# Perceiver stack with pooled context, attention, delta-rule and expert layers

A Trainium2 kernel in raw Bass, and a series of changes to it. Each change is traced through the code, then its result is given.

The kernel works through 16 tiles of 128 rows as two streams `u` in eight rounds, each engine running its own `Fori` loop inside one `nc.Block()`. The sync engine loads `xin[u]`, `segi[u]` and `CT[u]` ahead and stores `XN[u]`. The tensor engine writes the four banks of `PS[u]`, and the vector, scalar and pool engines do the pooling, norms, softmax, gates and residual adds, with most intermediates in views of `BIG[u]` and `MID[u]`. Order between engines comes from explicit semaphores, and the counts of the compute steps follow `nth(i, u, k, n)`, so a step done n times per tile reaches 2·n·i after i rounds. A round ends when the vector engine writes its sixth residual add into `XN[u]` and the sync engine stores it.

## The inputs

The reference program's inputs, by name, type and shape:

~~~text
x: float32 [64, 32, 256]
ctx_2048: float32 [64, 257, 256]
itok_BxS_0_1023: int32 [64, 32]
L0_xattn_decay: float32 []
L0_xattn_W_in: float32 [256, 256]
L0_xattn_b_in: float32 [256]
L0_xattn_W_out: float32 [256, 256]
L0_xattn_b_out: float32 [256]
L0_xattn_gamma: float32 [256]
L0_xattn_beta: float32 [256]
L0_attn_Wq: float32 [256, 256]
L0_attn_Wk: float32 [256, 256]
L0_attn_Wv: float32 [256, 256]
L0_attn_Wo: float32 [256, 256]
L0_ffn_w1: float32 [682, 256]
L0_ffn_w3: float32 [682, 256]
L0_ffn_w2: float32 [256, 682]
L1_xattn_W_kvc: float32 [256, 64]
L1_xattn_W_dq: float32 [256, 96]
L1_xattn_W_uq: float32 [96, 2048]
L1_xattn_W_qr: float32 [96, 1024]
L1_xattn_W_uk: float32 [64, 2048]
L1_xattn_W_kr: float32 [64, 64]
L1_xattn_W_uv: float32 [64, 2048]
L1_xattn_W_o: float32 [2048, 256]
L1_attn_Wq: float32 [192, 256]
L1_attn_Wk: float32 [192, 256]
L1_attn_Wv: float32 [192, 256]
L1_attn_Wo: float32 [256, 192]
L1_attn_Wb: float32 [6, 256]
L1_attn_Wa: float32 [6, 256]
L1_attn_Wg: float32 [192, 256]
L1_attn_conv_q: float32 [192, 4]
L1_attn_conv_k: float32 [192, 4]
L1_attn_conv_v: float32 [192, 4]
L1_attn_o_norm_w: float32 [32]
L1_attn_A_log: float32 [6]
L1_attn_dt_bias: float32 [6]
L1_ffn_Wg: float32 [8, 256]
L1_ffn_W1: float32 [8, 176, 256]
L1_ffn_W2: float32 [8, 176, 256]
L1_ffn_W3: float32 [8, 256, 176]
~~~

## The kernel

This version passes the check below. Parts that the changes do not touch are left out, as marked.

~~~python
from contextlib import ExitStack
from types import SimpleNamespace
import numpy as np
import concourse.bass as bass
from concourse import mybir
B, S, D, T = 64, 32, 256, 257
P = 128
BT = P // S
TILES = B // BT
STREAMS = 2
ROUNDS = TILES // STREAMS
DC = D // P
EPS = 1e-5
L0_HEAD = 8
FF, FFC = 682, 6
FFT = FF - (FFC - 1) * P
XH, HD, KVC, QC, R = 16, 128, 64, 96, 64
LOOKBACK = 8
NEG = -1e30
SH, SD = 6, 32
SV = SH * SD
CK = 4
QKVC = 5
NE, EH = 8, 176
MH = NE * EH
MHC = MH // P
HALF = MH // 2
STEPS = BT * 2
LEVELS = [2, 4, 8, 16]
# ... lines 30 to 34 left out
CONST = {}
# ... lines 36 to 39 left out
NCONST = _at
# ... lines 41 to 45 left out
    def put(name, v):
        a, b = CONST[name]
        t[:v.shape[0], a:b] = v
# ... lines 49 to 59 left out
    def angles(pos):
        a = pos.astype(np.float32)[:, None] * inv[None, :].astype(np.float32)
        return np.cos(a).astype(np.float32), np.sin(a).astype(np.float32)
# ... lines 63 to 80 left out
SEMS = """
ld_const ld_x0 ld_xs prep_pool ld_f0 ld_a0 ld_xw ld_s ld_m ternary kleft_ps pool_terms residual segf ln_var
ln_rstd seg8 good_lo good_both maskb kleft krope1 krope kleft1 kleft2 qr2 qrope qkvn rn gates gl dexp dts atp
abd pmp pbd onorm orn prep_ps binrep prep_act biasrep absum q_scaled ln_x lnT_ps pooledrep residual_ps lnT
vT_ps vT s0_ps e0 at_ps at av_ps attn0 f_ps ffn kleftT_ps qc_ps qc kleftT q_ps qT_ps s_ps qT e pT_ps pT oT o_ps
oc oT_ps cv_ps gb_ps dec_ps cv_u nat_ps kqT_ps kqT gram_ps t2inv lz_ps lz xbd lt_ps apply_ps applied uu onT_ps
# ... lines 87 to 89 left out
def perceiver_kernel(nc, x, ctxT, itok, consts, w, out):
    f32, bf16, i32, u32 = mybir.dt.float32, mybir.dt.bfloat16, mybir.dt.int32, mybir.dt.uint32
    ALU, ACT, AX = mybir.AluOpType, mybir.ActivationFunctionType, mybir.AxisListType
    MUL, ADD, SUB = ALU.mult, ALU.add, ALU.subtract
    U = range(STREAMS)
    ctx = ExitStack()
    with ctx:
        def sb(name, shape, dt=f32):
            return ctx.enter_context(nc.sbuf_tensor(name, shape, dt))
        C = sb("C", [P, NCONST])
# ... lines 100 to 102 left out
        beta = sb("beta", [P, D])
        coef = sb("coef", [P, T])
        Wqk0 = sb("Wqk0", [P, DC, 2 * D])
        Wv0 = sb("Wv0", [P, DC, D])
# ... lines 107 to 110 left out
        WQ = sb("WQ", [QC, XH, P])
        WK = sb("WK", [P, DC, P])
        WVO = sb("WVO", [P, XH // 2, D])
# ... lines 114 to 124 left out
        spread = sb("spread", [P, BT, P], bf16)
        mhalf = sb("mhalf", [P, 2 * SH])
        small = sb("small", [P, 16])
        def const(name, rows=P):
            a, b = CONST[name]
            return C[0:rows, a:b]
        ident = const("ident")
        BIG = [sb(f"big{u}", [P, 4640]) for u in U]
        MID = [sb(f"mid{u}", [P, 2432]) for u in U]
        xin = [sb(f"xin{u}", [P, D]) for u in U]
        X = [sb(f"X{u}", [P, D]) for u in U]
        XN = [sb(f"XN{u}", [P, D]) for u in U]
        XNT = [sb(f"XNT{u}", [P, DC, P]) for u in U]
        CT = [sb(f"CT{u}", [P, DC, BT, T]) for u in U]
# ... lines 139 to 143 left out
        ve = [sb(f"ve{u}", [P, 2]) for u in U]
        pooled = [sb(f"pooled{u}", [P, DC * BT]) for u in U]
        stat = [sb(f"stat{u}", [P, 64]) for u in U]
        oidx = [sb(f"oidx{u}", [P, NE], u32) for u in U]
        kltmp = [sb(f"kltmp{u}", [BT, R]) for u in U]
        KL = [sb(f"KL{u}", [BT, P + R]) for u in U]
        def view(t, a, *dims):
            n = 1
            for d in dims:
                n *= d
            v = t[:, a:a + n]
            if len(dims) == 2:
                return v.rearrange("p (a b) -> p a b", a=dims[0])
            if len(dims) == 3:
                return v.rearrange("p (a b c) -> p a b c", a=dims[0], b=dims[1])
            return v
        KR = [view(MID[u], 0, BT * 2, P) for u in U]
        KT = [view(MID[u], 1024, BT, T) for u in U]
        VL = [view(MID[u], 2052, BT, KVC) for u in U]
        KRtmp = [sb(f"krt{u}", [P, 2, BT * 2, R]) for u in U]
        good = [sb(f"good{u}", [P, 2, T]) for u in U]
        crep = [view(BIG[u], 1024, DC, BT, S) for u in U]
        prod = [view(BIG[u], 1280, DC * BT, T) for u in U]
        ytmp = [view(BIG[u], 3400, D) for u in U]
        QK0 = [view(BIG[u], 4096, 2 * D) for u in U]
        VT0 = [XN[u][:].rearrange("p (a b) -> p a b", a=DC) for u in U]
        E0 = [view(BIG[u], 0, BT * DC, D) for u in U]
        AT0 = [view(BIG[u], 2048, BT * DC, D) for u in U]
        AV0 = [view(BIG[u], 0, DC, P) for u in U]
        FT = [view(BIG[u], 0, 2, FFC * P // 2) for u in U]
        FU = [view(BIG[u], 768, 2, FFC * P // 2) for u in U]
        FG = [view(BIG[u], 1536, FFC, P) for u in U]
        QR = [view(BIG[u], 0, XH, P) for u in U]
        QT = [view(BIG[u], 2568, BT, XH * S) for u in U]
        QCT = [BIG[u][0:QC, 2048:2048 + P] for u in U]
        QRt = [view(BIG[u], 2568, XH, R) for u in U]
        OT = [view(BIG[u], 0, XH // 2, P) for u in U]
        PT = [view(BIG[u], 1024, 4, P) for u in U]
        EX = [[view(BIG[u], 1536 + 514 * k, 2, T) for k in range(2)] for u in U]
        OC = [[XN[u][:, k * P:(k + 1) * P] for k in range(2)] for u in U]
        CX = [BIG[u][:, 0:QKVC * BT * (S + CK - 1)].rearrange("p (c b s) -> p c b s", c=QKVC, b=BT) for u in U]
        CY = [view(BIG[u], 700, QKVC, P) for u in U]
        CTH = [view(BIG[u], 1340, QKVC, P) for u in U]
        SQ = [view(BIG[u], 1980, 2 * SH, SD) for u in U]
        QKVN = [view(BIG[u], 2364, 3 * SH, SD) for u in U]
        KQT = [view(BIG[u], 3840, 6, P) for u in U]
        ABD = {m: [view(BIG[u], 768 * k, SH, P) for u in U] for k, m in enumerate(LEVELS)}
        XBD = [view(BIG[u], 3072, SH, P) for u in U]
        PBD = [view(BIG[u], 3840, SH, P) for u in U]
        NAT = [view(MID[u], 0, 3 * SH + 6, SD) for u in U]
        BV = [view(MID[u], 576, SH, SD) for u in U]
        GS = [view(MID[u], 768, SH, SD) for u in U]
        DTI = [view(MID[u], 960, SH, S) for u in U]
        DTS = [view(MID[u], 1152, SH, S) for u in U]
        ATP = [view(MID[u], 1344, SH, S) for u in U]
        PMP = [view(MID[u], 1536, SH, S) for u in U]
        TP = [view(MID[u], 1728, SH, S) for u in U]
        XP = [view(MID[u], 1920, SH, S) for u in U]
        ZP = [view(MID[u], 2112, SH, S) for u in U]
        GL = ATP
        DEX = PMP
        WV = [view(MID[u], 0, SH, SD) for u in U]
        RV = [view(MID[u], 192, SH, SD) for u in U]
        UU = [view(MID[u], 384, SH, SD) for u in U]
        ON = [view(MID[u], 1728, SH, SD) for u in U]
        OSQ = [view(MID[u], 1920, SH, SD) for u in U]
        ONT = [view(MID[u], 0, 2, P) for u in U]
        GB = [view(BIG[u], 2940, SV + 2 * SH) for u in U]
        GTH = [view(BIG[u], 3144, SV + 2 * SH) for u in U]
        MT = [view(BIG[u], 0, 2, HALF // 2) for u in U]
        MU = [view(BIG[u], HALF, 2, HALF // 2) for u in U]
        MG = [view(BIG[u], 2 * HALF, MH) for u in U]
        GT = [view(MID[u], 0, MHC, P) for u in U]
# ... lines 217 to 230 left out
        Wkr = MID[1][0:KVC, 256:256 + R]
        quant = [view(CT[u][:].rearrange("p a b c -> p (a b c)"), 0, 1536) for u in U]
        PS = [ctx.enter_context(nc.psum_tensor(f"ps{u}", [P, 4, 512], f32)) for u in U]
        s = SimpleNamespace(**{n: ctx.enter_context(nc.semaphore(n)) for n in SEMS})
        ld_xin = [ctx.enter_context(nc.semaphore(f"ld_xin{u}")) for u in U]
        ld_ctx = [ctx.enter_context(nc.semaphore(f"ld_ctx{u}")) for u in U]
        ld_seg = [ctx.enter_context(nc.semaphore(f"ld_seg{u}")) for u in U]
        stored = [ctx.enter_context(nc.semaphore(f"stored{u}")) for u in U]
        x_v = x.rearrange("(t p) d -> t p d", p=P)
        out_v = out.rearrange("(t p) d -> t p d", p=P)
        itok_v = itok.rearrange("(t p) o -> t p o", p=P)
        def nth(i, u, k=0, n=1):
            return 2 * n * i + 2 * k + u + 1
        def wait_apart(eng, *pairs):
            pairs = [(sem, eng.snap(eng.to_reg(value))) for sem, value in pairs]
            eng.wait_ge(s.ld_const, 16)
            for sem, value in pairs:
                eng.wait_ge(sem, value)
        LNS = 7
        block = ctx.enter_context(nc.Block())
        @block.sync
        def _(sp):
            def load(t, u):
                sp.dma_start(xin[u][:], x_v[bass.ds(t, 1)].rearrange("a p d -> (a p) d")).then_inc(ld_xin[u], 16)
                sp.dma_start(segi[u][:], itok_v[bass.ds(t, 1)].rearrange("a p d -> (a p) d")).then_inc(ld_seg[u], 16)
            def load_ctx(t, u):
                for c in range(DC):
                    sp.dma_start(CT[u][:, c], ctxT[c * P:(c + 1) * P, bass.ds(t * BT, BT), :]).then_inc(ld_ctx[u], 16)
            for u in U:
                sp.sem_inc(stored[u], 16)
            sp.dma_start(C[:], consts).then_inc(s.ld_const, 16)
            for src, dst in ((w.W_in, Win_n), (w.W_outT, WoutT), (w.Wqk0, Wqk0[:])):
                sp.dma_start(dst, src.rearrange("(c p) n -> p c n", p=P)).then_inc(s.ld_x0, 16)
            sp.dma_start(binc, w.b_in).then_inc(s.ld_x0, 16)
            for dst, src in ((boutrep, w.b_out), (gamma[:], w.gamma), (beta[:], w.beta), (small[:, 0:1], w.decay),
                             (dtb[:], w.dt_bias), (small[:, 8:8 + SH], w.A_log), (onw[:], w.o_norm)):
                sp.dma_start(dst, src.to_broadcast([P, src.shape[1]])).then_inc(s.ld_x0, 16)
            for dst, src in ((WuqT, w.W_uqT), (WukT, w.W_ukT), (WuvT, w.W_uvT), (Wo_x, w.W_o)):
                sp.dma_start(dst, src.rearrange("(h p) n -> p h n", p=HD)).then_inc(s.ld_xs, 16)
            sp.dma_start(Wqr, w.W_qr.rearrange("p (h r) -> p h r", h=XH)).then_inc(s.ld_xs, 16)
            sp.dma_start(WkvcT, w.W_kvcT).then_inc(s.ld_xs, 16)
            sp.dma_start(Wkr, w.W_kr).then_inc(s.ld_xs, 16)
            sp.dma_start(WK[:, :, 0:KVC], w.W_kvc.rearrange("(c p) n -> p c n", p=P)).then_inc(s.ld_xs, 16)
            sp.wait_ge(s.prep_pool, 1)
            for k, src in enumerate((w.w1T, w.w3T)):
                sp.dma_start(W13[:, k, :, 0:FF], src.rearrange("(c p) n -> p c n", p=P)).then_inc(s.ld_f0, 16)
            sp.dma_start(W2[:, 0:FFC - 1], w.w2T[0:(FFC - 1) * P].rearrange("(c p) n -> p c n", p=P)).then_inc(s.ld_f0, 16)
            sp.dma_start(W2[0:FFT, FFC - 1], w.w2T[(FFC - 1) * P:FF]).then_inc(s.ld_f0, 16)
            for u in U:
                load(u, u)
            for src, dst in ((w.Wv0, Wv0), (w.Wo0, Wo0)):
                sp.dma_start(dst[:], src.rearrange("(c p) n -> p c n", p=P)).then_inc(s.ld_a0, 16)
            sp.dma_start(Wdq[:], w.W_dq.rearrange("(c p) n -> p c n", p=P)).then_inc(s.ld_xw, 16)
            for src, dst in ((w.Wqkv1, Wqkv), (w.Wgba, Wgba)):
                sp.dma_start(dst[:], src.rearrange("(c p) n -> p c n", p=P)).then_inc(s.ld_s, 16)
            sp.dma_start(convw[:], w.conv.rearrange("(c p) n -> p c n", p=P)).then_inc(s.ld_s, 16)
            sp.dma_start(Wo1[:, 0], w.WoT1[0:P]).then_inc(s.ld_s, 16)
            sp.dma_start(Wo1[SV - P:P, 1], w.WoT1[P:SV]).then_inc(s.ld_s, 16)
            for src, dst in ((w.WgT, Wr), (w.W1T, W1m), (w.W2T, W2m), (w.W3T, W3m)):
                sp.dma_start(dst[:], src.rearrange("(c p) n -> p c n", p=P)).then_inc(s.ld_m, 16)
            sp.wait_ge(s.ternary, 3)
            for u in U:
                load_ctx(u, u)
            with sp.Fori(0, ROUNDS - 1) as i:
                for u in U:
                    sp.wait_ge(s.kleft_ps, nth(i, u))
                    sp.wait_ge(s.pool_terms, nth(i, u))
                    load_ctx(2 * i + (2 + u), u)
                for u in U:
                    sp.wait_ge(s.residual, nth(i, u, 0, 6))
                    sp.wait_ge(s.segf, nth(i, u))
                    load(2 * i + (2 + u), u)
                for u in U:
                    sp.wait_ge(s.residual, nth(i, u, 5, 6))
                    sp.dma_start(out_v[bass.ds(2 * i + u, 1)].rearrange("a p d -> (a p) d"),
                                 XN[u][:]).then_inc(stored[u], 16)
            for u in U:
                sp.wait_ge(s.residual, nth(ROUNDS - 1, u, 5, 6))
                sp.dma_start(out_v[2 * (ROUNDS - 1) + u], XN[u][:]).then_inc(stored[u], 16)
            for u in U:
                sp.wait_ge(stored[u], 16 * (ROUNDS + 1))
        @block.gpsimd
        def _(pool):
            pool.memset(W13[:, :, :, FF:FFC * P], 0.0)
            pool.memset(W2[:, FFC - 1], 0.0).then_inc(s.prep_pool, 1)
            pool.memset(mhalf[:], -0.5).then_inc(s.prep_pool, 1)
            pool.wait_ge(s.ld_const, 16)
            pool.tensor_copy(spread[:], const("spread").rearrange("p (b q) -> p b q", b=BT)).then_inc(s.prep_pool, 1)
            pool.wait_ge(s.prep_pool, 2)
            with pool.Fori(0, ROUNDS) as i:
                def rstd(k):
                    for u in U:
                        pool.wait_ge(s.ln_var, nth(i, u, k, LNS))
                        pool.tensor_tensor(ve[u][:, 1:2], ve[u][:, 0:1], mhalf[:, 0:1], ALU.pow).then_inc(s.ln_rstd, 1)
                rstd(0)
                rstd(1)
                rstd(2)
                for u in U:
                    wait_apart(pool, (ld_seg[u], 16 * i + 16))
                    pool.tensor_copy(seg[u][:, 0:1], segi[u][:]).then_inc(s.segf, 1)
                    wait_apart(pool, (s.segf, nth(i, u)))
                    pool.tensor_scalar(seg[u][:, 1:2], seg[u][:, 0:1], float(-LOOKBACK), None, ADD).then_inc(s.seg8, 1)
                    pool.tensor_scalar(good[u][:, 0], const("key"), seg[u][:, 0:1], None, ALU.is_le)
# ... lines 334 to 345 left out
                        pool.tensor_tensor(t1[:, :, 0:R // 2], kb[:, :, KVC + R // 2:P],
                                           const("knsin").rearrange("p (c d) -> p c d", c=2), MUL)
                        last = pool.tensor_tensor(t1[:, :, R // 2:R], kb[:, :, KVC:KVC + R // 2],
                                                  const("ksin").rearrange("p (c d) -> p c d", c=2), MUL)
                    last.then_inc(s.krope1, 1)
                    pool.wait_ge(s.krope1, nth(i, u))
                    pool.tensor_tensor(KR[u][:, :, KVC:P], KRtmp[u][:, 0], KRtmp[u][:, 1], ADD).then_inc(s.krope, 1)
                for u in U:
                    pool.wait_ge(s.kleft, nth(i, u))
                    pool.tensor_tensor(KL[u][:, P:P + R], KL[u][:, KVC:P], const("lcos", BT), MUL)
                    pool.tensor_tensor(kltmp[u][:, 0:R // 2], KL[u][:, KVC + R // 2:P], const("lnsin", BT), MUL)
                    pool.tensor_tensor(kltmp[u][:, R // 2:R], KL[u][:, KVC:KVC + R // 2], const("lsin", BT),
                                       MUL).then_inc(s.kleft1, 1)
                    pool.wait_ge(s.kleft1, nth(i, u))
                    pool.tensor_tensor(KL[u][:, KVC:P], KL[u][:, P:P + R], kltmp[u][:], ADD).then_inc(s.kleft2, 1)
                rstd(3)
                rstd(4)
                for u in U:
                    pool.wait_ge(s.qr2, nth(i, u))
                    pool.tensor_tensor(QR[u][:, :, KVC:P], QR[u][:, :, KVC:P], QRt[u], ADD).then_inc(s.qrope, 1)
                rstd(5)
                for u in U:
                    pool.wait_ge(s.gates, nth(i, u, 3, 7))
                    pool.tensor_tensor(GL[u], const("incl").unsqueeze(1).to_broadcast([P, SH, S]),
                                       stat[u][:, 36:42].unsqueeze(2).to_broadcast([P, SH, S]), MUL).then_inc(s.gl, 1)
                for u in U:
                    pool.wait_ge(s.dexp, nth(i, u))
                    pool.tensor_tensor(DTI[u], DEX[u], const("incl").unsqueeze(1).to_broadcast([P, SH, S]),
                                       MUL)
                    pool.tensor_tensor(DTS[u], DEX[u], const("strict").unsqueeze(1).to_broadcast([P, SH, S]),
                                       MUL).then_inc(s.dts, 1)
                for u in U:
                    pool.wait_ge(s.qkvn, nth(i, u, 1, 4))
                    pool.tensor_tensor(stat[u][:, 12:24], stat[u][:, 0:12], mhalf[:], ALU.pow).then_inc(s.rn, 1)
                def expand(u, dst, src, maskname, done):
                    pool.tensor_tensor(dst.rearrange("p h (b j) -> p h b j", b=BT)[:],
                                       src.unsqueeze(2).to_broadcast([P, SH, BT, S]),
                                       const(maskname).rearrange("p (b j) -> p b j", b=BT).unsqueeze(1)
                                       .to_broadcast([P, SH, BT, S]), MUL).then_inc(done, 1)
                for k, m in enumerate(LEVELS):
                    for u in U:
                        if k == 0:
                            pool.wait_ge(s.atp, nth(i, u))
                        expand(u, ABD[m][u], ATP[u], f"off{m}", s.abd)
                for u in U:
                    pool.wait_ge(s.pmp, nth(i, u))
                    expand(u, PBD[u], PMP[u], "same", s.pbd)
                for u in U:
                    pool.wait_ge(s.onorm, nth(i, u, 1, 4))
                    pool.tensor_tensor(stat[u][:, 48:54], stat[u][:, 42:48], mhalf[:, 0:SH], ALU.pow).then_inc(s.orn, 1)
                rstd(6)
        @block.tensor
        def _(pe):
            mm, tr = pe.matmul, pe.transpose
            def chunks(o, lhs, rhs, n):
                for c in range(n):
                    last = mm(o, lhs(c), rhs(c), start=c == 0, stop=c == n - 1)
                return last
# ... lines 404 to 422 left out
                q = h % 2
                last = mm(PS[0][64 * q:64 * q + KVC, h // 4, (h // 2 % 2) * D:(h // 2 % 2 + 1) * D],
                          WuvT[:, h], Wo_x[:, h], start=True, stop=True)
            last.then_inc(s.prep_ps, 1)
            pe.wait_ge(s.absum, 1)
            mm(PS[1][:, 3, 0:3], ones[:, 0:P], small[:, 1:4], start=True, stop=True).then_inc(s.prep_ps, 1)
            for sem, n in ((s.ld_a0, 2), (s.ld_xw, 1), (s.ld_s, 5), (s.ld_m, 4)):
                pe.wait_ge(sem, 16 * n)
            pe.wait_ge(s.prep_act, 5)
            pe.wait_ge(s.prep_act, 4)
            pe.wait_ge(s.q_scaled, 1)
            pe.wait_ge(s.prep_pool, 3)
            pe.wait_ge(s.ternary, 3)
            with pe.Fori(0, ROUNDS) as i:
                def norm_T(k, need):
                    for u in U:
                        pe.wait_ge(s.ln_x, nth(i, u, need, LNS))
                        for c in range(DC):
                            last = tr(PS[u][:, 3, c * P:(c + 1) * P], XN[u][:, c * P:(c + 1) * P], ident)
                        last.then_inc(s.lnT_ps, 1)
                for u in U:
                    pe.wait_ge(ld_ctx[u], 32 * i + 32)
                    for b in range(BT):
                        for tc in range(2):
                            last = chunks(PS[u][:, b // 2, (b % 2 * 2 + tc) * P:(b % 2 * 2 + tc + 1) * P],
                                          lambda c: CT[u][:, c, b, tc * P:(tc + 1) * P], lambda c: WK[:, c], DC)
                    last
                    chunks(PS[u][0:BT, 2, 0:P], lambda c: CT[u][:, c, :, T - 1], lambda c: WK[:, c],
                           DC).then_inc(s.kleft_ps, 1)
                for u in U:
                    pe.wait_ge(s.pooledrep, nth(i, u))
                    chunks(PS[u][:, 3, 0:D], lambda c: crep[u][:, c], lambda c: Wc[:, c], DC).then_inc(s.residual_ps, 1)
                norm_T(0, 2)
                for u in U:
                    pe.wait_ge(s.lnT, nth(i, u, 0, 5))
                    pe.wait_ge(s.kleft, nth(i, u))
                    pe.wait_ge(s.kleft, nth(i, u))
                    chunks(PS[u][:, 0], lambda c: XNT[u][:, c], lambda c: Wqk0[:, c], DC)
                    for f in range(DC):
                        last = chunks(PS[u][:, 1, f * P:(f + 1) * P], lambda c: Wv0[:, c, f * P:(f + 1) * P],
                                      lambda c: XNT[u][:, c], DC)
                    last.then_inc(s.vT_ps, 1)
                for u in U:
                    pe.wait_ge(s.vT, nth(i, u))
                    pe.wait_ge(s.vT, nth(i, u))
# ... lines 468 to 489 left out
                for u in U:
                    pe.wait_ge(s.attn0, nth(i, u, 3, 4))
                    chunks(PS[u][:, 1, 0:D], lambda c: AV0[u][:, c], lambda c: Wo0[:, c], DC).then_inc(s.residual_ps, 1)
                norm_T(1, 3)
                for u in U:
# ... lines 495 to 500 left out
                for u in U:
                    pe.wait_ge(s.ffn, nth(i, u, 1, 2))
                    for f in range(FFC):
                        r = P if f < FFC - 1 else FFT
                        last = mm(PS[u][:, 0, 0:D], FG[u][0:r, f], W2[0:r, f], start=f == 0, stop=f == FFC - 1)
                    last.then_inc(s.residual_ps, 1)
                for u in U:
                    pe.wait_ge(s.krope, nth(i, u))
                    pe.wait_ge(s.kleft2, nth(i, u))
                    pe.wait_ge(s.residual, nth(i, u, 2, 6))
                    for k in range(BT * 2):
                        last = tr(PS[u][:, k // 4, (k % 4) * P:(k % 4 + 1) * P], KR[u][:, k], ident)
# ... lines 513 to 534 left out
                def scores(k, u):
                    b, pb = divmod(k, 2)
                    for q in range(2):
                        o = PS[u][:, q, 0:T]
                        mm(o, spread[:, b], mask[u][:], start=True, stop=False)
                        last = mm(o, QT[u][:, b, (2 * pb + q) * P:(2 * pb + q + 1) * P], KT[u][:, b],
                                  start=False, stop=True)
                    last.then_inc(s.s_ps, 1)
# ... lines 543 to 568 left out
                for u in U:
                    pe.wait_ge(s.oT, nth(i, u, STEPS - 1, STEPS))
                    for hp in range(XH // 2):
                        last = mm(PS[u][:, 0, 0:D], OT[u][:, hp], WVO[:, hp],
                                  start=hp == 0, stop=hp == XH // 2 - 1)
                    last.then_inc(s.residual_ps, 1)
                norm_T(3, 5)
                for u in U:
# ... lines 577 to 595 left out
                for u in U:
                    pe.wait_ge(s.qkvn, nth(i, u, 3, 4))
                    nat = MID[u][:, 0:3 * SV + SV]
                    for g in range(2):
# ... lines 600 to 615 left out
                def product(u, o, stationary, moving, done):
                    for h in range(SH):
                        last = mm(o[:, h * S:(h + 1) * S], stationary[:, h], moving[:, h], start=True, stop=True)
                    last.then_inc(done, 1)
# ... lines 620 to 647 left out
                for u in U:
                    pe.wait_ge(s.onT, nth(i, u))
                    mm(PS[u][:, 3, 0:D], ONT[u][:, 0], Wo1[:, 0], start=True, stop=False)
                    mm(PS[u][:, 3, 0:D], ONT[u][SV - P:P, 1], Wo1[SV - P:P, 1], start=False,
                       stop=True).then_inc(s.residual_ps, 1)
                norm_T(4, 6)
                for u in U:
# ... lines 655 to 673 left out
                for u in U:
                    pe.wait_ge(s.gT, nth(i, u))
                    chunks(PS[u][:, 3, 0:D], lambda c: GT[u][:, c], lambda c: W3m[:, c], MHC).then_inc(s.residual_ps, 1)
        @block.scalar
        def _(act):
# ... lines 679 to 686 left out
            act.copy(WVO[:].rearrange("p h d -> p (h d)"), PS[0][:].rearrange("p b n -> p (b n)")).then_inc(s.prep_act, 1)
            with act.Fori(0, ROUNDS) as i:
                def norm_T(k):
                    for u in U:
                        act.wait_ge(s.lnT_ps, nth(i, u, k, 5))
                        act.copy(XNT[u][:].rearrange("p c n -> p (c n)"), PS[u][:, 3, 0:D]).then_inc(s.lnT, 1)
# ... lines 693 to 804 left out
        def _(dve):
            steps = [0]
            def then(ins):
                steps[0] += 1
                ins.then_inc(s.prep_dve, 1)
                dve.wait_ge(s.prep_dve, steps[0])
# ... lines 811 to 813 left out
            then(dve.tensor_scalar(small[:, 5:6], small[:, 4:5], 0.5, 0.5, MUL, ADD))
            then(dve.tensor_scalar(coef[:], ones, small[:, 5:6], None, MUL))
            then(dve.tensor_tensor_scan(crev, coef[:], kfill, 0.0, MUL, ADD))
            dve.tensor_copy(coef[:], crev[:, ::-1])
            then(dve.reduce_sum(small[:, 6:7], crev, AX.X))
            then(dve.tensor_scalar(small[:, 14:16], binc, small[:, 6:7], None, MUL))
# ... lines 820 to 848 left out
                then(dve.tensor_scalar(quant[1], m, stat[0][:, 6 + k:7 + k], sc, ALU.is_lt, MUL))
                then(dve.tensor_tensor(quant[0], quant[0], quant[1], SUB))
                then(dve.tensor_tensor(quant[0], quant[0], m, SUB))
                dve.tensor_tensor(m, m, quant[0], ADD).then_inc(s.ternary, 1)
                dve.wait_ge(s.ternary, k + 1)
            with dve.Fori(0, ROUNDS) as i:
                def norm(k, src, src_sem, which=0, n=1):
                    for u in U:
                        if src_sem is None:
                            dve.wait_ge(ld_xin[u], 16 * i + 16)
                        else:
                            dve.wait_ge(src_sem, nth(i, u, which, n))
                        dve.bn_stats(st[u][:], src[u]).then_inc(s.ln_stats, 1)
                    for u in U:
                        wait_apart(dve, (s.ln_stats, nth(i, u, k, LNS)))
                        dve.bn_aggr(mv[u][:], st[u][:]).then_inc(s.ln_mv, 1)
                    for u in U:
                        dve.wait_ge(s.ln_mv, nth(i, u, k, LNS))
                        dve.tensor_scalar(ve[u][:, 0:1], mv[u][:, 1:2], EPS, None, ADD).then_inc(s.ln_var, 1)
                    for u in U:
                        dve.wait_ge(s.ln_rstd, nth(i, u, k, LNS))
                        if k == 0:
                            dve.wait_ge(stored[u], 16 * i + 16)
                        dve.tensor_scalar(XN[u][:], src[u], mv[u][:, 0:1], ve[u][:, 1:2], SUB, MUL).then_inc(s.ln_x, 1)
                for u in U:
                    dve.wait_ge(ld_ctx[u], 32 * i + 32)
                    for c in range(DC):
                        for b in range(BT):
                            k = c * BT + b
                            last = dve.tensor_tensor_reduce(prod[u][:, k], CT[u][:, c, b], coef[:], 1.0, 0.0, MUL, ADD,
                                                            pooled[u][:, k:k + 1])
                    last.then_inc(s.pool_terms, 1)
                for u in U:
                    dve.wait_ge(s.pool_terms, nth(i, u))
                    dve.tensor_copy(crep[u].rearrange("p c b s -> p (c b) s"),
                                    pooled[u][:].unsqueeze(2).to_broadcast([P, DC * BT, S])).then_inc(s.pooledrep, 1)
                norm(0, [xin[u][:] for u in U], None)
                for u in U:
                    dve.wait_ge(s.residual_ps, nth(i, u, 0, 6))
                    dve.wait_ge(s.ln_x, nth(i, u, 0, LNS))
                    dve.tensor_tensor(ytmp[u], XN[u][:], biasrep[:], ADD).then_inc(s.ysum, 1)
                for u in U:
                    dve.wait_ge(s.ysum, 4 * i + u + 1)
                    dve.tensor_tensor(ytmp[u], ytmp[u], PS[u][:, 3, 0:D], ADD).then_inc(s.ysum, 1)
                norm(1, ytmp, s.ysum, 1, 2)
                for u in U:
                    dve.wait_ge(s.ln_x, nth(i, u, 1, LNS))
                    dve.tensor_tensor(ytmp[u], XN[u][:], gamma[:], MUL).then_inc(s.gammad, 1)
                for u in U:
                    dve.wait_ge(s.gammad, 4 * i + u + 1)
                    dve.tensor_tensor(ytmp[u], ytmp[u], beta[:], ADD).then_inc(s.gammad, 1)
                for u in U:
                    dve.wait_ge(s.gammad, 4 * i + 2 + u + 1)
                    dve.tensor_tensor(X[u][:], ytmp[u], xin[u][:], ADD).then_inc(s.residual, 1)
                norm(2, [X[u][:] for u in U], s.residual, 0, 6)
                for u in U:
                    dve.wait_ge(s.s0_ps, nth(i, u))
# ... lines 906 to 923 left out
                for u in U:
                    dve.wait_ge(s.residual_ps, nth(i, u, 1, 6))
                    dve.tensor_tensor(X[u][:], X[u][:], PS[u][:, 1, 0:D], ADD).then_inc(s.residual, 1)
                norm(3, [X[u][:] for u in U], s.residual, 1, 6)
                for u in U:
                    dve.wait_ge(s.f_tanh, nth(i, u))
# ... lines 930 to 934 left out
                for u in U:
                    dve.wait_ge(s.residual_ps, nth(i, u, 2, 6))
                    dve.tensor_tensor(X[u][:], X[u][:], PS[u][:, 0, 0:D], ADD).then_inc(s.residual, 1)
                norm(4, [X[u][:] for u in U], s.residual, 2, 6)
                for u in U:
                    dve.wait_ge(s.qlat, nth(i, u))
# ... lines 941 to 947 left out
                def maxima(k, u):
                    dve.wait_ge(s.s_ps, nth(i, u, k, STEPS))
                    m = 4 * (k % 2)
                    dve.reduce_max(stat[u][:, m:m + 2], PS[u][:, 0:2, 0:T], AX.X, negate=True).then_inc(s.s_max, 1)
# ... lines 952 to 975 left out
                for u in U:
                    dve.wait_ge(s.residual_ps, nth(i, u, 3, 6))
                    dve.tensor_tensor(X[u][:], X[u][:], PS[u][:, 0, 0:D], ADD).then_inc(s.residual, 1)
                for u in U:
                    dve.wait_ge(s.residual, nth(i, u, 3, 6))
                    dve.memset(CX[u][:, :, :, 0:CK - 1], 0.0).then_inc(s.cv_pad, 1)
                norm(5, [X[u][:] for u in U], s.residual, 3, 6)
                for u in U:
                    dve.wait_ge(s.cv_ps, nth(i, u))
# ... lines 985 to 1029 left out
                for u in U:
                    dve.wait_ge(s.natural, nth(i, u, 1, 2))
                    dve.reduce_sum(stat[u][:, 0:12], SQ[u], AX.X).then_inc(s.qkvn, 1)
                for u in U:
                    dve.wait_ge(s.qkvn, nth(i, u, 0, 4))
                    dve.tensor_scalar(stat[u][:, 0:6], stat[u][:, 0:6], 4e-6, float(SD), ADD, MUL)
                    dve.tensor_scalar(stat[u][:, 6:12], stat[u][:, 6:12], 4e-6, None, ADD).then_inc(s.qkvn, 1)
                for u in U:
                    dve.wait_ge(s.rn, nth(i, u))
                    dve.tensor_tensor(NAT[u][:, 0:2 * SH], QKVN[u][:, 0:2 * SH],
                                      stat[u][:, 12:24].unsqueeze(2).to_broadcast([P, 2 * SH, SD]), MUL).then_inc(s.qkvn, 1)
                for u in U:
                    dve.wait_ge(s.qkvn, nth(i, u, 2, 4))
                    dve.wait_ge(s.gates, nth(i, u, 4, 7))
                    dve.tensor_tensor(NAT[u][:, 2 * SH:3 * SH], NAT[u][:, SH:2 * SH],
                                      stat[u][:, 24:30].unsqueeze(2).to_broadcast([P, SH, SD]), MUL)
                    dve.tensor_tensor(BV[u], QKVN[u][:, 2 * SH:3 * SH],
                                      stat[u][:, 30:36].unsqueeze(2).to_broadcast([P, SH, SD]), MUL).then_inc(s.qkvn, 1)
                for u in U:
                    dve.wait_ge(s.gram_ps, nth(i, u))
# ... lines 1050 to 1065 left out
                def expand_x(k):
                    for u in U:
                        dve.tensor_tensor(XBD[u].rearrange("p h (b j) -> p h b j", b=BT),
                                          XP[u].unsqueeze(2).to_broadcast([P, SH, BT, S]),
                                          const("same").rearrange("p (b j) -> p b j", b=BT).unsqueeze(1)
                                          .to_broadcast([P, SH, BT, S]), MUL).then_inc(s.xbd, 1)
# ... lines 1072 to 1106 left out
                for u in U:
                    dve.wait_ge(s.residual_ps, nth(i, u, 4, 6))
                    dve.tensor_tensor(X[u][:], X[u][:], PS[u][:, 3, 0:D], ADD).then_inc(s.residual, 1)
                norm(6, [X[u][:] for u in U], s.residual, 4, 6)
                for u in U:
                    dve.wait_ge(s.rt_ps, nth(i, u))
# ... lines 1113 to 1151 left out
                for u in U:
                    dve.wait_ge(s.residual_ps, nth(i, u, 5, 6))
                    dve.tensor_tensor(XN[u][:], X[u][:], PS[u][:, 3, 0:D], ADD).then_inc(s.residual, 1)
_WEIGHTS = ["W_in", "W_outT", "b_in", "b_out", "gamma", "beta", "decay", "dt_bias", "A_log", "o_norm", "Wqk0", "Wv0",
            "Wo0", "w1T", "w3T", "w2T", "W_kvc", "W_kvcT", "W_dq", "W_uqT", "W_qr", "W_ukT", "W_kr", "W_uvT", "W_o",
            "Wqkv1", "Wgba", "conv", "WoT1", "WgT", "W1T", "W2T", "W3T"]
def lay_out(a):
    def t(v):
        return v.T
# ... lines 1161 to 1184 left out
def kernel(**inputs):
# ... lines 1186 to 1189 left out
    for name, v in lay_out({k: np.asarray(v) for k, v in inputs.items()}).items():
        v = np.ascontiguousarray(v)
        arrays[f"in_{name}"] = v
        aps[name] = nc.dram_tensor(f"in_{name}", v.shape, mybir.dt.from_np(v.dtype), kind="ExternalInput").ap()
    out = nc.dram_tensor("out", (B * S, D), mybir.dt.float32, kind="ExternalOutput").ap()
# ... lines 1195 to 1199 left out
~~~

## The check

Each version is built for the chip and then run in the instruction-level simulator with its race detector on. The run must end, and the outputs must be finite and agree with the reference within bounds. A version can fail by a data race (a PSUM bank conflict among them), a semaphore race, a deadlock, NaN or inf, wrong values, a read of memory that it has not written, or a refusal by the build. The simulator fills memory that was never written with NaN and refuses most reads of bytes that still belong to an earlier tile.

## Change 1, to the kernel above

~~~diff
--- before.py
+++ after.py
@@ -256,8 +256,6 @@
             def load_ctx(t, u):
                 for c in range(DC):
                     sp.dma_start(CT[u][:, c], ctxT[c * P:(c + 1) * P, bass.ds(t * BT, BT), :]).then_inc(ld_ctx[u], 16)
-            for u in U:
-                sp.sem_inc(stored[u], 16)
             sp.dma_start(C[:], consts).then_inc(s.ld_const, 16)
             for src, dst in ((w.W_in, Win_n), (w.W_outT, WoutT), (w.Wqk0, Wqk0[:])):
                 sp.dma_start(dst, src.rearrange("(c p) n -> p c n", p=P)).then_inc(s.ld_x0, 16)
@@ -308,7 +306,7 @@
                 sp.wait_ge(s.residual, nth(ROUNDS - 1, u, 5, 6))
                 sp.dma_start(out_v[2 * (ROUNDS - 1) + u], XN[u][:]).then_inc(stored[u], 16)
             for u in U:
-                sp.wait_ge(stored[u], 16 * (ROUNDS + 1))
+                sp.wait_ge(stored[u], 16 * ROUNDS)
         @block.gpsimd
         def _(pool):
             pool.memset(W13[:, :, :, FF:FFC * P], 0.0)
@@ -442,6 +440,7 @@
                         last.then_inc(s.lnT_ps, 1)
                 for u in U:
                     pe.wait_ge(ld_ctx[u], 32 * i + 32)
+                    pe.wait_ge(s.residual, 12 * i)
                     for b in range(BT):
                         for tc in range(2):
                             last = chunks(PS[u][:, b // 2, (b % 2 * 2 + tc) * P:(b % 2 * 2 + tc + 1) * P],
@@ -868,7 +867,7 @@
                     for u in U:
                         dve.wait_ge(s.ln_rstd, nth(i, u, k, LNS))
                         if k == 0:
-                            dve.wait_ge(stored[u], 16 * i + 16)
+                            dve.wait_ge(stored[u], 16 * i)
                         dve.tensor_scalar(XN[u][:], src[u], mv[u][:, 0:1], ve[u][:, 1:2], SUB, MUL).then_inc(s.ln_x, 1)
                 for u in U:
                     dve.wait_ge(ld_ctx[u], 32 * i + 32)
~~~

The change drops the initial `sem_inc` of 16 on each `stored[u]`, lowers both waits on those semaphores by 16, and makes the tensor engine wait for `s.residual` at `12 * i` before each round's first matmuls. Two things are to be checked: whether `norm(0)` overwrites `XN[u]` only after the previous round's store has read it, and whether `s.residual` reaches `12 * i` without that round's matmuls.

Round r's store is issued by `block.sync` once `s.residual` reaches `nth(r, u, 5, 6)`, that is 12r + 11 + u, and it adds 16 to `stored[u]`. Counted from zero, `stored[u]` stands at 16·i when the stores of rounds 0 to i − 1 have landed. `norm(0)` of round i waits for that count before writing `XN[u]`, and round i's own store needs that write, so at most one store per stream is in flight. The Trainium skill's page "DMA: Bandwidth & Descriptors" says that the full 16 means all data landed. The overwrite therefore follows the read. The closing `16 * ROUNDS` is 128, which is seven loop stores and one tail store.

`s.residual` receives six vector-engine adds per tile, twelve per round. The last pair of round i − 1 waits for `s.residual_ps` at 12i − 1 and 12i. The `W3m` matmuls raise those counts, and they stand before the new wait in the tensor engine's stream. The count 12·i thus arrives without any matmul of round i, and round 0 waits for zero.

Verdict: it passes the check.

Result: the version passed the check.

## Change 2, on top of change 1

~~~diff
--- before.py
+++ after.py
@@ -440,7 +440,6 @@
                         last.then_inc(s.lnT_ps, 1)
                 for u in U:
                     pe.wait_ge(ld_ctx[u], 32 * i + 32)
-                    pe.wait_ge(s.residual, 12 * i)
                     for b in range(BT):
                         for tc in range(2):
                             last = chunks(PS[u][:, b // 2, (b % 2 * 2 + tc) * P:(b % 2 * 2 + tc + 1) * P],
@@ -871,6 +870,7 @@
                         dve.tensor_scalar(XN[u][:], src[u], mv[u][:, 0:1], ve[u][:, 1:2], SUB, MUL).then_inc(s.ln_x, 1)
                 for u in U:
                     dve.wait_ge(ld_ctx[u], 32 * i + 32)
+                    dve.wait_ge(s.residual_ps, 12 * i)
                     for c in range(DC):
                         for b in range(BT):
                             k = c * BT + b
~~~

The change removes the tensor engine's wait on `s.residual` at the top of each round and adds a vector-engine wait on `s.residual_ps` at `12 * i` before the pooling products. Two things are to be checked: whether the round's first matmuls write `PS[u]` only after every earlier read of those banks, and whether `s.residual_ps` gains exactly twelve counts per round before that wait.

The `WK` matmuls write banks 0 and 1 of `PS[u]`, then `PS[u][0:BT, 2, 0:P]`. In the previous round, `norm(6)` starts only after the fifth residual add, and `norm_T(4, 6)` holds the tensor engine for its `s.ln_x`, so adds two to five, and the `ytmp[u]` step before the first, have read their banks. The expert phase's results end up in `GT[u]`, and the tensor engine waits for `s.gT` before the `W3m` matmuls. Only the sixth add reads later, and it reads `PS[u][:, 3, 0:D]`. Bank 3 is next written by the `Wc` matmuls, behind `s.pooledrep`, which the vector engine raises after that add on a queue that the skill's PSUM page calls strict FIFO. Banks 0 to 2 are free without the removed line, and the kernel above, which passes, has no such line.

`s.residual_ps` rises at `Wc`, `Wo0`, `W2`, `WVO`, `Wo1` and `W3m`, six times for each of two streams. The vector engine's final add of round i − 1 already waited for 12(i − 1) + 12 = 12·i. The new wait asks for a count already reached, and for zero in round 0.

Verdict: it passes the check.

Result: the version passed the check.

## Change 3, to the kernel above

~~~diff
--- before.py
+++ after.py
@@ -442,6 +442,7 @@
                         last.then_inc(s.lnT_ps, 1)
                 for u in U:
                     pe.wait_ge(ld_ctx[u], 32 * i + 32)
+                    pe.wait_ge(s.residual, 12 * i)
                     for b in range(BT):
                         for tc in range(2):
                             last = chunks(PS[u][:, b // 2, (b % 2 * 2 + tc) * P:(b % 2 * 2 + tc + 1) * P],
@@ -872,6 +873,7 @@
                         dve.tensor_scalar(XN[u][:], src[u], mv[u][:, 0:1], ve[u][:, 1:2], SUB, MUL).then_inc(s.ln_x, 1)
                 for u in U:
                     dve.wait_ge(ld_ctx[u], 32 * i + 32)
+                    dve.wait_ge(s.residual_ps, 12 * i)
                     for c in range(DC):
                         for b in range(BT):
                             k = c * BT + b
~~~

The change adds two waits at the top of each round, the tensor engine's on `s.residual` and the vector engine's on `s.residual_ps`, both at `12 * i`. Two things are to be checked: whether the two engines can never each wait for an increment that the other has yet to cause, and whether `12 * i` equals the increments each semaphore receives in the preceding rounds.

The tensor engine's wait needs all residual adds of earlier rounds. The last of them, the adds into `XN[u]` of round i − 1, stand on the vector engine before the pooling loop that holds its new wait. The vector engine's wait needs the `W3m` matmuls of round i − 1, which stand on the tensor engine before the `WK` loop that holds the other new wait. Those adds need those matmuls, and those matmuls need `s.gT` of their own round. Each wait depends on the other engine only for work that it issues before reaching its own wait, so no circle can close.

`s.residual_ps` rises at the `Wc`, `Wo0`, `W2`, `WVO`, `Wo1` and `W3m` matmuls, and `s.residual` at the six adds that follow them. With two streams each gains twelve per round. The last count of round i − 1 is `nth(i - 1, 1, 5, 6)` = 12(i − 1) + 12 = 12·i, so `12 * i` is the exact total, from 0 in round 0 to 84 in round 7.

Verdict: it passes the check.

Result: the version passed the check.

## Change 4, on top of change 2

~~~diff
--- before.py
+++ after.py
@@ -163,8 +163,8 @@
         KRtmp = [sb(f"krt{u}", [P, 2, BT * 2, R]) for u in U]
         good = [sb(f"good{u}", [P, 2, T]) for u in U]
         crep = [view(BIG[u], 1024, DC, BT, S) for u in U]
-        prod = [view(BIG[u], 1280, DC * BT, T) for u in U]
-        ytmp = [view(BIG[u], 3400, D) for u in U]
+        prod = [view(BIG[u], 1280, T) for u in U]
+        ytmp = [view(BIG[u], 1544, D) for u in U]
         QK0 = [view(BIG[u], 4096, 2 * D) for u in U]
         VT0 = [XN[u][:].rearrange("p (a b) -> p a b", a=DC) for u in U]
         E0 = [view(BIG[u], 0, BT * DC, D) for u in U]
@@ -363,6 +363,9 @@
                     pool.tensor_tensor(QR[u][:, :, KVC:P], QR[u][:, :, KVC:P], QRt[u], ADD).then_inc(s.qrope, 1)
                 rstd(5)
                 for u in U:
+                    pool.wait_ge(s.qkvn, nth(i, u, 1, 4))
+                    pool.tensor_tensor(stat[u][:, 12:24], stat[u][:, 0:12], mhalf[:], ALU.pow).then_inc(s.rn, 1)
+                for u in U:
                     pool.wait_ge(s.gates, nth(i, u, 3, 7))
                     pool.tensor_tensor(GL[u], const("incl").unsqueeze(1).to_broadcast([P, SH, S]),
                                        stat[u][:, 36:42].unsqueeze(2).to_broadcast([P, SH, S]), MUL).then_inc(s.gl, 1)
@@ -372,9 +375,6 @@
                                        MUL)
                     pool.tensor_tensor(DTS[u], DEX[u], const("strict").unsqueeze(1).to_broadcast([P, SH, S]),
                                        MUL).then_inc(s.dts, 1)
-                for u in U:
-                    pool.wait_ge(s.qkvn, nth(i, u, 1, 4))
-                    pool.tensor_tensor(stat[u][:, 12:24], stat[u][:, 0:12], mhalf[:], ALU.pow).then_inc(s.rn, 1)
                 def expand(u, dst, src, maskname, done):
                     pool.tensor_tensor(dst.rearrange("p h (b j) -> p h b j", b=BT)[:],
                                        src.unsqueeze(2).to_broadcast([P, SH, BT, S]),
@@ -440,6 +440,7 @@
                         last.then_inc(s.lnT_ps, 1)
                 for u in U:
                     pe.wait_ge(ld_ctx[u], 32 * i + 32)
+                    pe.wait_ge(s.residual, 12 * i)
                     for b in range(BT):
                         for tc in range(2):
                             last = chunks(PS[u][:, b // 2, (b % 2 * 2 + tc) * P:(b % 2 * 2 + tc + 1) * P],
@@ -874,7 +875,7 @@
                     for c in range(DC):
                         for b in range(BT):
                             k = c * BT + b
-                            last = dve.tensor_tensor_reduce(prod[u][:, k], CT[u][:, c, b], coef[:], 1.0, 0.0, MUL, ADD,
+                            last = dve.tensor_tensor_reduce(prod[u], CT[u][:, c, b], coef[:], 1.0, 0.0, MUL, ADD,
                                                             pooled[u][:, k:k + 1])
                     last.then_inc(s.pool_terms, 1)
                 for u in U:
~~~

The change shrinks `prod` to one reused row, moves `ytmp` to column 1544, moves the `s.rn` power step ahead of the `GL` and `DTI`/`DTS` steps, and restores the tensor engine's `s.residual` wait. Two things are to be checked: whether the moved `ytmp` and reused `prod` overlap no live data in `BIG[u]`, and whether `s.qkvn` reaches its awaited count without `s.gl` or `s.dts`.

`crep[u]` occupies columns 1024 to 1279 of `BIG[u]`, the new `prod[u]` 1280 to 1536 and the new `ytmp[u]` 1544 to 1799, so these three do not overlap. `prod[u]`, however, is now one row of 257 columns, and the pooling loop issues eight `tensor_tensor_reduce` instructions per stream, all with that row as output. `then_inc` is attached only to the eighth, and nothing waits between them. In round 0, stream 0, the product for `b` = 1 writes columns 1280 to 1536 with no wait on the product for `b` = 0. The skill's VectorE page says that the drain between two operations is no data-visibility fence, so the two writes are unordered, a data race.

On a chip this would spoil only scratch, since the sums go to separate columns of `pooled[u]`.

The moved step waits for `s.qkvn` at 8i + 3 + u, which the vector engine raises behind `s.natural`. `s.gl` and `s.dts` now wait for that too, a possible second danger, but it lies far behind the pooling loop, which is met first.

Verdict: it fails with a data race.

Result: the version failed with a data race.

~~~text
RaceCondition: Single-core race (core 0)
WRITE(big0) without proper synchronization with prior op WRITE(big0) which is DVE instruction #36, but this WRITE is only synchronized with DVE instructions through #35.
Prior Instruction I-2075 : DVE TENSOR_TENSOR_REDUCE wait:S[residual_ps]>=R[DVE_tmp_2072] out=[dt.float32@big0_set+1280:[[4640, 128], [1, 257]], dt.float32@pooled0_set:[[8, 128], [1, 1]]] in=[dt.float32@CT0_set:[[2056, 128], [1, 257]], dt.float32@coef_set:[[257, 128], [1, 257]], 0, 1] isa_opcode=174 verify=True op_name=TENSOR_TENSOR_REDUCE rd1_en=True subdim=0 shape=CustomDveShape.TTSS imm2=0.0 row=1 perf_max=0 stateful=False 
[cut]
~~~

## Change 5, on top of change 3

~~~diff
--- before.py
+++ after.py
@@ -442,7 +442,6 @@
                         last.then_inc(s.lnT_ps, 1)
                 for u in U:
                     pe.wait_ge(ld_ctx[u], 32 * i + 32)
-                    pe.wait_ge(s.residual, 12 * i)
                     for b in range(BT):
                         for tc in range(2):
                             last = chunks(PS[u][:, b // 2, (b % 2 * 2 + tc) * P:(b % 2 * 2 + tc + 1) * P],
~~~

The change removes the tensor engine's wait on `s.residual` at the top of each round and keeps the vector engine's wait on `s.residual_ps` before the pooling products. Two things are to be checked: whether other waits order the previous round's reads of `PS[u]` before the `WK` matmuls overwrite them, and whether the kept wait at `12 * i` depends only on matmuls of earlier rounds.

At the start of a round the `WK` matmuls overwrite banks 0 and 1 of `PS[u]` and part of bank 2. The previous round's residual adds two to five, and the `ytmp[u]` step before the first, read banks 0, 1 and 3 before `norm(6)`, and `norm_T(4, 6)` makes the tensor engine wait for the `s.ln_x` of that norm. The expert phase's PSUM results become `GT[u]`, and `pe.wait_ge(s.gT, nth(i, u))` stands before the `W3m` matmuls for both streams. The one read left over is the sixth add's, from `PS[u][:, 3, 0:D]`. Bank 3 is next written by the `Wc` matmuls, which wait for `s.pooledrep`, a step behind that add on the vector engine's strict FIFO queue. The banks that `WK` writes are therefore free, as in the kernel above, which passes without the removed line.

`s.residual_ps` gains six per stream and twelve per round, ending with `W3m`. Round i's first increment, at `Wc`, needs `s.pooledrep` and so comes after the kept wait. The count 12·i is the total of rounds 0 to i − 1, and the vector engine's last add already waited for it.

Verdict: it passes the check.

Result: the version passed the check.
